# A change to a kernel

A Trainium2 kernel in raw Bass. Each change is traced through the code before it is run; then its result is given, and at the end why.

## The inputs

From the reference program:

~~~python
kernel_name = 'mk_prb_d2_jaxref_r8_5d6802'
~~~

The reference program's inputs, by name, type and shape:

~~~text
L0_attn_x: float32 [2, 512, 256]
L0_attn_rope_cache: float32 [512, 128]
L0_attn_position_ids: int32 [1, 512]
L0_attn_W_qkvz: float32 [256, 12288]
L0_attn_W_ba: float32 [256, 64]
L0_attn_conv_w: float32 [8192, 4]
L0_attn_dt_bias: float32 [32]
L0_attn_A_log: float32 [32]
L0_attn_norm_w: float32 [128]
L0_attn_W_out: float32 [4096, 256]
L0_ffn_w_gate_up: float32 [2048, 256]
L0_ffn_w_proj: float32 [256, 1024]
L1_attn_w_q: float32 [256, 256]
L1_attn_w_k: float32 [256, 64]
L1_attn_w_v: float32 [256, 64]
L1_attn_w_o: float32 [256, 256]
L1_attn_attn_norm_w: float32 [256]
L1_attn_moe_norm_w: float32 [256]
L1_attn_gate_w: float32 [256, 8]
L1_attn_w1: float32 [8, 256, 128]
L1_attn_w3: float32 [8, 256, 128]
L1_attn_w2: float32 [8, 128, 256]
L1_ffn_w1: float32 [1024, 256]
L1_ffn_b1: float32 [1024]
L1_ffn_w2: float32 [256, 1024]
L1_ffn_b2: float32 [256]
~~~

## The kernel

This version passes the check below. Parts that the changes do not touch are left out, as marked.

~~~python
from contextlib import ExitStack
import numpy as np
import concourse.bass as bass
from concourse import mybir
F32 = mybir.dt.float32
BF16 = mybir.dt.bfloat16
I32 = mybir.dt.int32
ALU = mybir.AluOpType
ACT = mybir.ActivationFunctionType
AX = mybir.AxisListType.X
P = 128
B, T, D = 2, 512, 256
KD = D // P
HK, VR, DH = 16, 2, 128
C = 64
NCH = T // C
BLK = (2 + VR) * DH
QKVZ = BLK + VR * DH
HC = VR * NCH
W = HK * VR * NCH
FF = 1024
LN_EPS, L2_EPS, RMS_EPS = 1e-5, 1e-6, 1e-6
NEG_EG, EG, KDEC, BETA, EL0, EL1 = range(6)
KINDS = 6
HEADS, KVH, HD = 16, 4, 16
REP = HEADS // KVH
SLOT = 32
TT = B * T // P
QT = T // P
EXPERTS = 8
Q_PARTS, K_PARTS = (0, 1, 0, 1, 2, 0), (0, 0, 1, 1, 0, 2)
SPLITS = len(Q_PARTS)
USED = SPLITS * HD
class Signal:
    def __init__(self, nc, name, per=1, unit=1):
        self.sem, self.per, self.unit = nc.alloc_semaphore(name, num=min(nc.free_semaphores)), per, unit
    def __call__(self, i=None, k=0):
        return self.sem, self.unit * (k * self.per + (self.per if i is None else i + 1))
def signals(nc, table):
    return {name: Signal(nc, name, abs(per), 1 if per > 0 else 16) for name, per in table.items()}
def stage_end(nc, made):
    ids = sorted(x.sem.num for x in made.values())
    assert ids == list(range(ids[0], ids[0] + len(ids)))
    nc.all_engine_barrier(sems_to_clear=range(ids[0], ids[-1] + 1))
    for x in made.values():
        nc.release_semaphore(x.sem)
class Chain:
    def __init__(self, engine, sig):
        self.engine, self.sig, self.n = engine, sig, 0
    def step(self, instruction):
        instruction.then_inc(self.sig.sem, 1)
        self.n += 1
        self.engine.wait_ge(self.sig.sem, self.n)
        return self.n - 1
def staged(nc, stage):
    return lambda n, shape, dt=F32: stage.enter_context(nc.sbuf_tensor(n, shape, dt))
def weave(*parts):
    live = {i: p for i, p in enumerate(parts) if p}
    at = dict.fromkeys(live, 0)
    while live:
        i = min(live, key=lambda x: live[x][2] + (at[x] + 0.5) / live[x][1] * (live[x][3] - live[x][2]))
        at[i] += 1
        if next(live[i][0], "end") == "end":
            assert at[i] == live[i][1], (live[i], at[i])
            del live[i]
def build(nc, known, a, out):
    bank, pair = psum(nc)
    sb = lambda n, shape, dt=F32: nc.alloc_sbuf_tensor(n, shape, dt)
    dram = lambda n, shape: nc.dram_tensor(n, shape, F32, kind="Internal").ap()
# ... lines 70 to 72 left out
    m["xT"] = sb("xT", [P, KD, NCH, P])
    m["tab"] = sb("tab", [P, HK, KINDS, VR, NCH])
    m["g"], m["gc"] = sb("g", [P, W]), sb("gc", [P, W])
    m["nw"], m["cwall"] = sb("nw", [P, 1]), sb("cwall", [P, (2 + VR) * HK, 4])
    m["stats"] = sb("bn", [P, NCH, 6]), sb("mv", [P, NCH, 2]), sb("rs", [P, 16])
    m["xT_d"] = dram("xT_d", [KD, P, B, T])
# ... lines 79 to 85 left out
    sb = staged(nc, outer)
# ... lines 87 to 108 left out
def psum(nc):
    pair = [nc.alloc_psum_tensor(f"banks{i}", [P, 2, 512], F32) for i in range(4)]
    return [pair[i // 2][:, i % 2, :] for i in range(8)], pair
def prep(nc, a, bank, sb, tmp, m):
# ... lines 113 to 116 left out
    con = lambda n, shape, dt=F32: nc.alloc_sbuf_tensor("c_" + n, shape, dt)
# ... lines 118 to 124 left out
    wba, xn = tmp("wba", [P, KD, 64]), tmp("xn", [P, NCH, D])
    dtb, alog = tmp("dtb", [P, HK * VR]), tmp("alog", [P, HK * VR])
    ta, tm, sp_ = (tmp(n, [P, W]) for n in ("ta", "tm", "sp"))
    four = lambda t: t[:, :].rearrange("p (k h n) -> p k h n", k=HK, h=VR)
    heads = lambda t: t[:, :].rearrange("p (k h) -> p k h", k=HK).unsqueeze(3).to_broadcast([P, HK, VR, NCH])
    ba = bank[2][:, :].rearrange("p (n k c) -> p k c n", n=NCH, k=HK)
    scratch = tab[:, :, :, :, :].rearrange("p k a h n -> p (k a h n)")
    part, col, *t = [scratch[:, i * P:(i + 1) * P].bitcast(I32) for i in range(8)]
    def on_sync(sp):
        for b in range(B):
            sp.dma_start(xa[b * C:(b + 1) * C, :, :], a["L0_attn_x"][b].rearrange("(n i) d -> i n d", i=C)).then_inc(s["px"].sem, 16)
        sp.wait_ge(*s["pxT"]())
        for b in range(B):
            for k in range(KD):
                sp.dma_start(m["xT_d"][k, :, b, :].rearrange("p (n i) -> p n i", i=C), xT[:, k, :, b * C:(b + 1) * C]).then_inc(s["pxTd"].sem, 16)
        sp.wait_ge(*s["pxTd"]())
    def on_gpsimd(pool):
        pool.iota(part[:, :], pattern=[[0, P]], base=0, channel_multiplier=1).then_inc(s["iota"].sem, 1)
        pool.iota(col[:, :], pattern=[[1, P]], base=0, channel_multiplier=0).then_inc(s["iota"].sem, 1)
        pool.wait_ge(*s["pln"](2))
        pool.wait_ge(s["const"].sem, n_const)
        pool.tensor_tensor(rs[:, 0:NCH], rs[:, 0:NCH], c["neghalf"][:, 0:NCH], ALU.pow).then_inc(s["prs"].sem, 1)
# ... lines 147 to 200 left out
        v.wait_ge(*s["pact"](3))
        gate.step(v.tensor_scalar(tab[:, :, NEG_EG, :, :], tab[:, :, EG, :, :], -1.0, None, ALU.mult))
        return ch.n
    def on_tensor(pe):
        pe.wait_ge(*s["pln"](3))
        pe.wait_ge(s["const"].sem, n_const)
        for n in range(NCH):
            if n >= 2:
                pe.wait_ge(*s["pxT"](n - 2))
            for k in range(KD):
                ins = pe.transpose(bank[n % 2][:, k * P:(k + 1) * P], xn[:, n, k * P:(k + 1) * P], c["ident"][:, :])
            ins.then_inc(s["pxTp"].sem, 1)
        pe.wait_ge(*s["pxT"]())
        pe.wait_ge(*s["pwba"]())
        for n in range(NCH):
            for k in range(KD):
                ins = pe.matmul(bank[2][:, n * 64:(n + 1) * 64], xT[:, k, n, :], wba[:, k, :], start=(k == 0), stop=(k == KD - 1))
        ins.then_inc(s["pba"].sem, 1)
        pe.wait_ge(*s["pgate"](5))
        pe.matmul(bank[2][:, 0:W], c["blktri"][:, :], g[:, :], start=True, stop=True)
        pe.matmul(bank[2][:, W:2 * W], c["same"][:, :], g[:, :], start=True, stop=True)
        for b in range(B):
            ins = pe.matmul(bank[3][:, b * W:(b + 1) * W], c["of"][b][:, :], g[:, :], start=True, stop=True)
        ins.then_inc(s["pgsum"].sem, 1)
    def on_scalar(act):
        act.dma_start(wba[:, :, :], a["L0_attn_W_ba"].rearrange("(k p) n -> p k n", p=P)).then_inc(s["pwba"].sem, 16)
        act.dma_start(m["cwall"][:, :, :], a["L0_attn_conv_w"].rearrange("(h p) j -> p h j", p=P)).then_inc(s["psmall"].sem, 16)
        act.dma_start(dtb[:, :], a["L0_attn_dt_bias"].partition_broadcast(P)).then_inc(s["psmall"].sem, 16)
        act.dma_start(alog[:, :], a["L0_attn_A_log"].partition_broadcast(P)).then_inc(s["psmall"].sem, 16)
        act.dma_start(m["nw"][:, :], a["L0_attn_norm_w"].rearrange("(p o) -> p o", o=1)).then_inc(s["psmall"].sem, 16)
        for n in range(NCH):
            act.wait_ge(*s["pxTp"](n))
            for k in range(KD):
                ins = act.copy(xT[:, k, n, :], bank[n % 2][:, k * P:(k + 1) * P])
            ins.then_inc(s["pxT"].sem, 1)
        act.wait_ge(*s["pba"]())
        act.activation(tab[:, :, BETA, :, :], ba[:, :, 0:VR, :], ACT.Sigmoid).then_inc(s["pact"].sem, 1)
        act.wait_ge(*s["pgate"](1))
        act.wait_ge(*s["psmall"]())
        act.activation(alog[:, :], alog[:, :], ACT.Exp)
        act.activation(tm[:, :], tm[:, :], ACT.Exp, scale=-1.0).then_inc(s["pact"].sem, 1)
        act.wait_ge(*s["pgate"](2))
        act.activation(sp_[:, :], tm[:, :], ACT.Ln).then_inc(s["pact"].sem, 1)
        act.wait_ge(*s["pgate"](7))
        act.activation(tab[:, :, KDEC, :, :], four(tm), ACT.Exp)
        act.activation(tab[:, :, EG, :, :], four(gc), ACT.Exp)
        for b, kind in ((0, EL0), (1, EL1)):
            ins = act.activation(tab[:, :, kind, :, :], bank[3][:, b * W:(b + 1) * W].rearrange("p (k h n) -> p k h n", k=HK, h=VR), ACT.Exp)
        ins.then_inc(s["pact"].sem, 1)
    n_const = on_vector(nc.vector)
    on_sync(nc.sync)
    on_gpsimd(nc.gpsimd)
    on_tensor(nc.tensor)
    on_scalar(nc.scalar)
    stage_end(nc, s)
    return c
PREP, REC, OUT = 40, 3 * NCH + 1, 4 + NCH
def gdn(nc, a, c, pair, bank, sb, dram, m):
    s = signals(nc, {
        "wqk": -2, "xsq": -2, "wv": -1, "xsv": -4, "wz": -1, "cm_out": -1, "blk": -8, "tu_out": -2, "base": -16, "wo": -1,
        "proj": 4, "Ep": 1, "Tp": 4, "KQ": 2, "zp": 4, "P2a_p": 2, "T16_p": 2, "U16_p": 2, "P2b_p": 1, "Ub_p": 1, "vT": 4,
        "KSp": 8, "TR": 8, "SUp": 8, "AV": 8, "oTp": 4, "wout": 4,
        "tap0": 4, "Y": 4, "Eexp": 1, "sqn": 4, "kT": 2, "z": 4, "P2a": 2, "UBlo": 1, "P2b": 1, "QSs": 8, "V2": 8, "V0": 8, "ssq": 8, "oT": 4,
        "gt": 1, "Esub": 1, "Emin": 1, "tap": 12, "norm": 5, "CM": 2, "sub": 31, "T16": 2, "U16": 2, "vn": 4, "UBhi": 1,
        "S0": 1, "R": 8, "S": 8, "o": 8, "ms": 1, "y": 4, "E": 1, "nrm": 1, "nEs": 1, "rq": 1, "zq": 1, "TU0": 2, "Sd": 8, "osz": 8, "rn": 1, "ogn": 2,
        "at0": 4, "tb0": 2})
    tab, g, gc, cw = m["tab"], m["g"], m["gc"], m["cwall"]
    xT, yacc = m["xT"], m["yacc"]
    two = lambda n, shape: [sb(f"{n}{i}", shape) for i in range(2)]
    wqk, wv = sb("wqk", [P, 2, KD, BLK]), sb("wv", [P, KD, BLK])
    wz, wo = sb("wz", [P, KD, VR * DH]), sb("wo", [P, VR, D])
    xs = sb("xs", [P, KD, 3, B, P])
    Yc = sb("Yc", [P, 2, B, T])
    Yqk, Yv = two("Yqk", [P, 2, NCH, B, C]), sb("Yv", [P, VR, NCH, B, C])
    kt, sq = two("kt", [P, NCH, DH]), sb("sq", [P, HC, C])
    nq, nk, nrm, rq, ink = (sb(n, [P, NCH]) for n in ("nq", "nk", "nrm", "rq", "ink"))
    skd, sk, nsk = two("skd", [P, VR, NCH]), sb("sk", [P, VR, NCH]), sb("nsk", [P, VR, NCH])
    vn, sz = two("vn", [P, NCH, VR, DH]), two("sz", [P, NCH, VR, DH])
    gt, E, CM = (sb(n, [P, VR, NCH, C]) for n in ("gt", "E", "CM"))
    AT, UB = two("AT", [P, VR, NCH, P]), two("UB", [P, HC, P])
    blk, tb, ub, tmp16 = (sb(n, [P, 16, 16]) for n in ("blk", "tb", "ub", "tmp16"))
    St, Sd = sb("St", [P, B, VR, DH]), sb("Sd", [P, B, VR, DH])
    R, QS, V0, V2 = (sb(n, [P, VR, DH]) for n in ("R", "QS", "V0", "V2"))
    og, ss, rn = two("og", [P, NCH, VR, DH]), two("ss", [P, HC]), two("rn", [P, HC])
    oT, junk = sb("oT", [P, VR, 2, P]), sb("junk", [P, VR, DH])
    cm_d, t_d, u_d = dram("cm_d", [P, HC, C]), dram("t_d", [P, 16, 16]), dram("u_d", [P, 16, 16])
    by_head = lambda t: t[:, :, :, :].rearrange("p h n i -> p (h n) i")
    Tn, U, P2, CMf = sq[:, :, :], by_head(E), by_head(gt), by_head(CM)
    P2b = gt[:, 0, :, :].rearrange("p n i -> p (n i)").rearrange("p (m i) -> p m i", i=32)
    Wq = a["L0_attn_W_qkvz"].rearrange("(k p) (h n) -> p k h n", p=P, n=QKVZ)
    Wo = a["L0_attn_W_out"].rearrange("(k h p) n -> p k h n", p=P, h=VR)
    of_head = lambda t, k: t[:, k * HC:(k + 1) * HC]
    six = lambda t: t.unsqueeze(2).to_broadcast([P, HC, C])
    rows_of = lambda mask, n=HC: c[mask][:, :].unsqueeze(1).to_broadcast([P, n, C])
    conv_w = lambda k, t: cw[:, (k, k + HK, k * VR + 2 * HK, k * VR + 2 * HK + 1)[t], :]
    pR, pV, pS = bank[5], bank[6], (bank[7][:, 0:256], bank[6][:, 256:512])
    chunks = lambda b_: b_.rearrange("p (m i) -> p m i", i=C)
    def sp_load_qk(sp, k):
        if k:
            sp.wait_ge(*s["proj"](1, k - 1))
        sp.dma_start(wqk[:, 0, :, :], Wq[:, :, k // 4, 0:BLK]).then_inc(s["wqk"].sem, 16)
        sp.dma_start(wqk[:, 1, :, :], Wq[:, :, k // 4 + 4, 0:BLK]).then_inc(s["wqk"].sem, 16)
        for b in range(B):
            sp.dma_start(xs[:, :, 0, b, :], m["xT_d"][:, :, b, (k % 4) * P:(k % 4 + 1) * P].rearrange("k p t -> p k t")).then_inc(s["xsq"].sem, 16)
    def sp_load_v(sp, k):
        if k:
            sp.wait_ge(*s["proj"](3, k - 1))
            sp.wait_ge(*s["zp"](3, k - 1))
        sp.dma_start(wv[:, :, :], Wq[:, :, k // 2 + 8, 0:BLK]).then_inc(s["wv"].sem, 16)
        for b in range(B):
            for v in range(VR):
                t0 = (k % 2) * 2 * P + v * P
                sp.dma_start(xs[:, :, 1 + v, b, :], m["xT_d"][:, :, b, t0:t0 + P].rearrange("k p t -> p k t")).then_inc(s["xsv"].sem, 16)
        sp.dma_start(wz[:, :, :], Wq[:, :, k, BLK:QKVZ]).then_inc(s["wz"].sem, 16)
    def sp_prepare(sp, k):
        for _ in range(6):
            yield
        if k + 1 < HK:
            sp_load_qk(sp, k + 1)
        for _ in range(12):
            yield
        sp.wait_ge(*s["CM"](1, k))
        sp.dma_start(cm_d, by_head(CM)).then_inc(s["cm_out"].sem, 16)
        sp.wait_ge(*s["cm_out"](0, k))
        if k:
            sp.wait_ge(*s["sub"](30, k - 1))
        for i in range(8):
            b, q = divmod(i, 4)
            r0 = b * C + q * 16
            sp.dma_start(blk[i * 16:(i + 1) * 16, :, :], cm_d[r0:r0 + 16, :, q * 16:(q + 1) * 16].rearrange("j m i -> m j i")).then_inc(s["blk"].sem, 16)
        for _ in range(7):
            yield
        sp.wait_ge(*s["sub"](30, k))
        sp.dma_start(t_d, tb[:, :, :]).then_inc(s["tu_out"].sem, 16)
        sp.dma_start(u_d, ub[:, :, :]).then_inc(s["tu_out"].sem, 16)
        sp.wait_ge(*s["tu_out"](1, k))
        sp.wait_ge(*s["TU0"](1, k))
        for i in range(8):
            b, q = divmod(i, 4)
            r0 = b * C + q * 16
            for dst, own in ((Tn, t_d), (U, u_d)):
                sp.dma_start(dst[r0:r0 + 16, :, q * 16:(q + 1) * 16], own[i * 16:(i + 1) * 16, :, :].rearrange("m i c -> i m c")).then_inc(s["base"].sem, 16)
        if k + 1 < HK:
            sp_load_v(sp, k + 1)
        for _ in range(14):
            yield
    def sp_finish(sp, k):
        if k:
            sp.wait_ge(*s["wout"](3, k - 1))
        sp.dma_start(wo[:, :, :], Wo[:, k, :, :]).then_inc(s["wo"].sem, 16)
        for _ in range(OUT - 1):
            yield
    def pe_project(pe, k, t):
        x_at, wt = (0, wqk[:, t, :, :]) if t < 2 else (t - 1, wv[:, :, :])
        pe.wait_ge(*(s["wqk"](1, k) if t < 2 else s["wv"](0, k)))
        pe.wait_ge(*(s["xsq"](1, k) if t < 2 else s["xsv"](3, k)))
        if t == 0 and k:
            pe.wait_ge(*s["vn"](3, k - 1))
        elif t == 1:
            pe.wait_ge(*s["Esub"](0, k))
        elif t == 2:
            pe.wait_ge(*s["sqn"](1, k))
        elif t == 3:
            pe.wait_ge(*s["CM"](1, k))
            pe.wait_ge(*s["sqn"](3, k))
        for b in range(B):
            for d in range(KD):
                ins = pe.matmul(pair[t % 2][:, b, :], xs[:, d, x_at, b, :], wt[:, d, :], start=(d == 0), stop=(d == KD - 1))
        ins.then_inc(s["proj"].sem, 1)
    def pe_z(pe, k, r):
        pe.wait_ge(*s["wz"](0, k))
        pe.wait_ge(*(s["z"](r - 1, k) if r else s["CM"](0, k)))
        for u in range(2):
            for d in range(KD):
                ins = pe.matmul(bank[4][:, u * 256:(u + 1) * 256], xT[:, d, 2 * r + u, :], wz[:, d, :], start=(d == 0), stop=(d == KD - 1))
        ins.then_inc(s["zp"].sem, 1)
    def pe_by_token(pe, k, t):
        pe.wait_ge(*s["Y"](t, k))
        pe.wait_ge(*s["tap"](3 * t + 2, k))
        for half in range(2):
            for u in range(4):
                ins = pe.transpose(bank[2 * t + half][:, u * P:(u + 1) * P], Yqk[k % 2][:, t, half * 4 + u, :, :].rearrange("p b i -> p (b i)"), c["ident"][:, :])
            ins.then_inc(s["Tp"].sem, 1)
    def pe_scores(pe, k, half):
        for u in range(4):
            n = half * 4 + u
            for b in range(B):
                ins = pe.matmul(bank[(4, 3)[half]][b * C:(b + 1) * C, u * P:(u + 1) * P], Yqk[k % 2][:, 1, n, b, :], Yqk[k % 2][:, 0:2, n, b, :], start=True, stop=True)
        ins.then_inc(s["KQ"].sem, 1)
    def pe_turn_v(pe, k, r):
        if r == 0:
            pe.wait_ge(*s["Y"](3, k))
            pe.wait_ge(*s["tap"](11, k))
        if r >= 2:
            pe.wait_ge(*s["vn"](r - 2, k))
        for u in range(2):
            for h in range(VR):
                ins = pe.transpose(bank[r % 2][:, (2 * u + h) * P:(2 * u + h + 1) * P], Yv[:, h, 2 * r + u, :, :].rearrange("p b i -> p (b i)"), c["ident"][:, :])
        ins.then_inc(s["vT"].sem, 1)
    def pe_pairs(pe, signal, lhs, rhs, r):
        for j in range(8):
            for b in range(B):
                bp = slice(b * C, (b + 1) * C)
                ins = pe.matmul(bank[2 + r][bp, j * C:(j + 1) * C], lhs[bp, r * 8 + j, :], rhs[bp, r * 8 + j, :], start=True, stop=True)
        ins.then_inc(s[signal].sem, 1)
    def pe_prepare(pe, k):
        pe_project(pe, k, 0)
        yield
        yield
        pe.wait_ge(*s["gt"](0, k))
        if k:
            pe.wait_ge(*s["UBhi"](0, k - 1))
        for h in range(VR):
            ins = pe.matmul(bank[2 + h], c["same"][:, :], gt[:, h, :, :], start=True, stop=True)
        ins.then_inc(s["Ep"].sem, 1)
        for _ in range(3):
            yield
        pe_project(pe, k, 1)
        yield
        pe_by_token(pe, k, 0)
# ... lines 421 to 470 left out
        yield
        pe_turn_v(pe, k, 3)
        yield
        pe.wait_ge(*s["U16"](1, k))
        for i in range(HC):
            for b in range(B):
                lo = b * C
                ins = pe.matmul(bank[2][lo + 32:lo + 64, i * 32:(i + 1) * 32], CMf[lo:lo + 32, i, 32:64], Tn[lo:lo + 32, i, 0:32], start=True, stop=True)
        ins.then_inc(s["P2b_p"].sem, 1)
        yield
        pe.wait_ge(*s["P2b"](0, k))
        for i in range(HC):
            for b in range(B):
                lo, hi = b * C, b * C + 32
                ins = pe.matmul(bank[3][lo:lo + 32, i * 32:(i + 1) * 32], P2b[hi:hi + 32, i, :], U[hi:hi + 32, i, 32:64], start=True, stop=True)
        ins.then_inc(s["Ub_p"].sem, 1)
        yield
    def pe_recur(pe, k):
        Y, U_, A_, K_ = Yqk[k % 2], UB[k % 2], AT[k % 2], kt[k % 2]
        pe.wait_ge(*s["UBhi"](0, k))
        pe.wait_ge(*s["UBlo"](0, k))
        pe.wait_ge(*s["S0"](0, k))
        for n in range(NCH):
            if n:
                pe.wait_ge(*s["S"](n - 1, k))
                pe.wait_ge(*s["o"](n - 1, k))
            elif k:
                pe.wait_ge(*s["o"](7, k - 1))
            for t, at in ((1, 0), (0, 256)):
                for b in range(B):
                    ins = pe.matmul(pR[b * C:(b + 1) * C, at:at + 256], Y[:, t, n, b, :], St[:, b, :, :], start=True, stop=True)
            ins.then_inc(s["KSp"].sem, 1)
            yield
            pe.wait_ge(*s["R"](n, k))
            if n or k:
                pe.wait_ge(*s["V0"](8 * k + n - 1))
            for h in range(VR):
                ins = pe.matmul(pV[:, h * DH:(h + 1) * DH], U_[:, h * NCH + n, :], R[:, h, :], start=True, stop=True)
            ins.then_inc(s["TR"].sem, 1)
            yield
            pe.wait_ge(*s["V0"](n, k))
            for b in range(B):
                bp = slice(b * C, (b + 1) * C)
                ins = pe.matmul(pS[b], K_[bp, n, :], V2[bp, :, :], start=True, stop=True)
            ins.then_inc(s["SUp"].sem, 1)
            pe.wait_ge(*s["QSs"](n, k))
            for h in range(VR):
                ins = pe.matmul(pR[:, h * DH:(h + 1) * DH], A_[:, h, n, :], V0[:, h, :], start=True, stop=True)
            ins.then_inc(s["AV"].sem, 1)
            yield
    def pe_finish(pe, k):
        yield
        yield
        yield
        pe.wait_ge(*s["wo"](0, k))
        pe.wait_ge(*s["z"](3, min(k + 2, HK - 1)))
        for r in range(NCH // 2):
            pe.wait_ge(*s["ogn"](r // 2, k))
            if r:
                pe.wait_ge(*s["y"](r - 1, k))
            elif k:
                pe.wait_ge(*s["y"](3, k - 1))
            for h in range(VR):
                for u in range(2):
                    ins = pe.transpose(bank[4][:, (2 * h + u) * P:(2 * h + u + 1) * P], og[k % 2][:, 2 * r + u, h, :], c["ident"][:, :])
            ins.then_inc(s["oTp"].sem, 1)
            yield
            pe.wait_ge(*s["oT"](r, k))
            for u in range(2):
                for h in range(VR):
                    ins = pe.matmul(bank[4][:, u * 256:(u + 1) * 256], oT[:, h, u, :], wo[:, h, :], start=(h == 0), stop=(h == VR - 1))
            ins.then_inc(s["wout"].sem, 1)
            yield
    def act_first_tap(act, k, t):
        act.wait_ge(*s["proj"](t, k))
        if t >= 2:
            act.wait_ge(*s["Y"](t - 2, k))
        act.activation(Yc[:, t % 2, :, :], pair[t % 2][:, :, :], ACT.Copy, scale=conv_w(k, t)[:, 3:4]).then_inc(s["tap0"].sem, 1)
    def act_silu(act, k, t):
        act.wait_ge(*s["tap"](3 * t + 2, k))
        if t == 0 and k >= 2:
            act.wait_ge(*s["KSp"](7, k - 2))
        if t == 2 and k:
            act.wait_ge(*s["vT"](3, k - 1))
        dst = Yqk[k % 2][:, t] if t < 2 else Yv[:, t - 2]
        for b in range(B):
            ins = act.activation(dst[:, :, b, :], Yc[:, t % 2, b, :].rearrange("p (n i) -> p n i", i=C), ACT.Silu)
        ins.then_inc(s["Y"].sem, 1)
    def act_squares(act, k, t, half):
        act.wait_ge(*s["Tp"](2 * t + half, k))
        if t == 0 and half == 0 and k:
            act.wait_ge(*s["rq"](0, k - 1))
            act.wait_ge(*s["P2b_p"](0, k - 1))
        elif t:
            act.wait_ge(*s["sqn"](half, k))
        for u in range(4):
            n = half * 4 + u
            ins = act.activation(sq[:, 2 * n:2 * n + 2, :].rearrange("p m i -> p (m i)"), bank[2 * t + half][:, u * P:(u + 1) * P], ACT.Square, accum_out=(nq, nk)[t][:, n:n + 1])
        ins.then_inc(s["sqn"].sem, 1)
    def act_z(act, k, r):
        act.wait_ge(*s["zp"](r, k))
        if r == 0 and k >= 2:
            act.wait_ge(*s["osz"](7, k - 2))
        act.activation(sz[k % 2][:, 2 * r:2 * r + 2, :, :], bank[4].rearrange("p (n h d) -> p n h d", n=2, h=VR), ACT.Silu).then_inc(s["z"].sem, 1)
    def act_prepare(act, k):
        yield
        act_first_tap(act, k, 0)
        for _ in range(4):
            yield
        act_silu(act, k, 0)
        yield
        act_first_tap(act, k, 1)
        act.wait_ge(*s["Emin"](0, k))
        act.activation(by_head(E), by_head(E), ACT.Exp).then_inc(s["Eexp"].sem, 1)
        yield
        act_squares(act, k, 0, 0)
        yield
        act_squares(act, k, 0, 1)
        yield
        yield
        act_silu(act, k, 1)
        yield
        yield
        act_squares(act, k, 1, 0)
        yield
        act_squares(act, k, 1, 1)
        yield
        if k >= 2:
            act.wait_ge(*s["SUp"](7, k - 2))
        for half in range(2):
            act.copy(kt[k % 2][:, half * 4:half * 4 + 4, :], bank[2 + half].rearrange("p (n d) -> p n d", d=DH)).then_inc(s["kT"].sem, 1)
        for _ in range(5):
            yield
        act_first_tap(act, k, 2)
        yield
        act_z(act, k, 0)
        yield
        act_first_tap(act, k, 3)
        yield
        yield
        act_z(act, k, 1)
# ... lines 612 to 641 left out
    def act_squared(act, k, n):
        act.wait_ge(*s["osz"](n, k))
        if n or k:
            act.wait_ge(*s["ssq"](8 * k + n - 1))
        for h in range(VR):
            ins = act.activation(junk[:, h, :], og[k % 2][:, n, h, :], ACT.Square, accum_out=ss[k % 2][:, n * VR + h:n * VR + h + 1])
        ins.then_inc(s["ssq"].sem, 1)
    def act_recur(act, k):
# ... lines 650 to 652 left out
        for n in range(NCH):
# ... lines 654 to 657 left out
            for h in range(VR):
                ins = act.activation(QS[:, h, :], pR[:, 256 + h * DH:256 + (h + 1) * DH], ACT.Copy, scale=tab[:, k, EG, h, n:n + 1])
            ins.then_inc(s["QSs"].sem, 1)
            act.wait_ge(*s["TR"](n, k))
            if n or k:
                act.wait_ge(*s["AV"](8 * k + n - 1))
            for h in range(VR):
                ins = act.activation(V2[:, h, :], pV[:, h * DH:(h + 1) * DH], ACT.Copy, scale=skd[k % 2][:, h, n:n + 1])
            ins.then_inc(s["V2"].sem, 1)
            act.copy(V0[:, :, :], pV[:, 0:256].rearrange("p (h d) -> p h d", h=VR)).then_inc(s["V0"].sem, 1)
# ... lines 668 to 672 left out
    def act_finish(act, k):
        yield
        yield
        yield
        for r in range(NCH // 2):
            act.wait_ge(*s["oTp"](r, k))
            if r or k:
                act.wait_ge(*s["wout"](4 * k + r - 1))
            act.activation(oT[:, :, :, :], bank[4].rearrange("p (h n t) -> p h n t", h=VR, n=2), ACT.Copy, scale=m["nw"][:, 0:1]).then_inc(s["oT"].sem, 1)
            yield
            yield
    def v_taps(v, k, t, js):
        for j in js:
            v.wait_ge(*(s["tap0"](t, k) if j == 1 else s["tap"](3 * t + j - 2, k)))
            y = Yc[:, t % 2, :, j:T]
            v.scalar_tensor_tensor(y, pair[t % 2][:, :, 0:T - j], conv_w(k, t)[:, 3 - j:4 - j], y, ALU.mult, ALU.add).then_inc(s["tap"].sem, 1)
    def v_decayed(v, k, half):
        src = bank[(4, 3)[half]].rearrange("p (n t i) -> p n t i", t=2, i=C)
        v.wait_ge(*s["KQ"](half, k))
        rows = slice(half * 4, half * 4 + 4)
        for h in range(VR):
            v.tensor_tensor(CM[:, h, rows, :], src[:, :, 1, :], E[:, h, rows, :], ALU.mult)
            for b in range(B):
                bp = slice(b * C, (b + 1) * C)
                ins = v.tensor_tensor(AT[k % 2][bp, h, rows, bp], src[bp, :, 0, :], E[bp, h, rows, :], ALU.mult)
        ins.then_inc(s["CM"].sem, 1)
    def v_substitute(v, k, rows):
        for i in rows:
            t3 = tmp16[:, 0:i, 0:i]
            v.tensor_tensor(t3, blk[:, 0:i, i].unsqueeze(1).to_broadcast([P, i, i]), tb[:, 0:i, 0:i].rearrange("p j c -> p c j"), ALU.mult).then_inc(s["sub"].sem, 1)
            v.wait_ge(*s["sub"](2 * i - 2, k))
            v.tensor_reduce(tb[:, i, 0:i], t3, AX, ALU.add).then_inc(s["sub"].sem, 1)
            v.wait_ge(*s["sub"](2 * i - 1, k))
    def v_masked(v, k, name, dst, mask, r):
        v.wait_ge(*s[name + "_p"](r, k))
        v.copy_predicated(dst[:, r * 8:r * 8 + 8, :], rows_of(mask, 8), chunks(bank[2 + r])).then_inc(s[name].sem, 1)
    def v_scale(v, k, r):
        v.wait_ge(*s["vT"](r, k))
        if r == 0:
            v.wait_ge(*s["nrm"](0, k))
            if k >= 2:
                v.wait_ge(*s["R"](7, k - 2))
        v.tensor_tensor(vn[k % 2][:, 2 * r:2 * r + 2, :, :].rearrange("p n h d -> p n (h d)"), bank[r % 2].rearrange("p (n e) -> p n e", n=2),
                        nrm[:, 2 * r:2 * r + 2].unsqueeze(2).to_broadcast([P, 2, VR * DH]), ALU.mult).then_inc(s["vn"].sem, 1)
    def v_prepare(v, k):
        yield
# ... lines 719 to 743 left out
        v.wait_ge(*s["sqn"](3, k))
        v.tensor_scalar(nq[:, :], nq[:, :], L2_EPS, float(DH), ALU.add, ALU.mult)
        v.tensor_scalar(nk[:, :], nk[:, :], L2_EPS, None, ALU.add).then_inc(s["norm"].sem, 1)
        yield
# ... lines 748 to 815 left out
    def v_recur(v, k):
# ... lines 817 to 822 left out
        for n in range(NCH):
# ... lines 824 to 826 left out
            for h in range(VR):
                ins = v.scalar_tensor_tensor(R[:, h, :], pR[:, h * DH:(h + 1) * DH], tab[:, k, NEG_EG, h, n:n + 1], vn[k % 2][:, n, h, :], ALU.mult, ALU.add)
            ins.then_inc(s["R"].sem, 1)
            yield
# ... lines 831 to 840 left out
    def v_finish(v, k):
        v.wait_ge(*s["ssq"](7, k))
        v.tensor_scalar(ss[k % 2][:, :], ss[k % 2][:, :], 1.0 / DH, RMS_EPS, ALU.mult, ALU.add).then_inc(s["ms"].sem, 1)
        yield
        yield
        yield
        for r in range(NCH // 2):
            yield
            v.wait_ge(*s["wout"](r, k))
            ya = yacc[:, 2 * r:2 * r + 2, :].rearrange("p n d -> p (n d)")
            v.tensor_tensor(ya, ya, bank[4], ALU.add).then_inc(s["y"].sem, 1)
            yield
    def pool_prepare(pool, k):
# ... lines 854 to 881 left out
        pool.wait_ge(*s["rq"](0, k))
        pool.tensor_tensor(zf, zf, rq[:, :].unsqueeze(2).to_broadcast([P, NCH, VR * DH]), ALU.mult).then_inc(s["zq"].sem, 1)
        for _ in range(13):
            yield
    def pool_osz(pool, k, n):
        pool.wait_ge(*s["o"](n, k))
        pool.tensor_tensor(og[k % 2][:, n, :, :], og[k % 2][:, n, :, :], sz[k % 2][:, n, :, :], ALU.mult).then_inc(s["osz"].sem, 1)
    def pool_recur(pool, k):
        pool.wait_ge(*s["zq"](0, k))
        for n in range(NCH):
# ... lines 892 to 895 left out
            for b in range(B):
                ins = pool.tensor_tensor(Sd[:, b, :, :], St[:, b, :, :], tab[:, k, EL0 + b, :, n].unsqueeze(2).to_broadcast([P, VR, DH]), ALU.mult)
            ins.then_inc(s["Sd"].sem, 1)
            if n:
# ... lines 900 to 904 left out
    def pool_finish(pool, k):
        pool.wait_ge(*s["ms"](0, k))
        pool.tensor_tensor(rn[k % 2][:, :], ss[k % 2][:, :], c["neghalf"][:, 0:HC], ALU.pow).then_inc(s["rn"].sem, 1)
        yield
        pool.wait_ge(*s["rn"](0, k))
        ogr = og[k % 2][:, :, :, :].rearrange("p n h d -> p (n h) d")
        for half in range(2):
            rows = slice(half * NCH, (half + 1) * NCH)
            pool.tensor_tensor(ogr[:, rows, :], ogr[:, rows, :], rn[k % 2][:, rows].unsqueeze(2).to_broadcast([P, NCH, DH]), ALU.mult).then_inc(s["ogn"].sem, 1)
            yield
        for _ in range(NCH):
            yield
    def sp_recur(sp, k):
        for _ in range(REC - 1):
            yield
    def turns(engine, prepare, recur, finish):
        for k in range(-1, HK + 1):
            weave((recur(engine, k), REC, 0.03, 1.0) if 0 <= k < HK else None,
                  (prepare(engine, k + 1), PREP, 0.0, 1.0) if k + 1 < HK else None,
                  (finish(engine, k - 1), OUT, 0.66, 1.0) if k >= 1 else None)
    def on_sync(sp):
        sp_load_qk(sp, 0)
        sp_load_v(sp, 0)
        turns(sp, sp_prepare, sp_recur, sp_finish)
    def on_vector(v):
        v.memset(tb[:, :, :], 0.0).then_inc(s["tb0"].sem, 1)
        v.wait_ge(*s["tb0"](0))
        for i in range(16):
            ins = v.memset(tb[:, i, i:i + 1], 1.0)
        ins.then_inc(s["tb0"].sem, 1)
        v.wait_ge(*s["tb0"](1))
        v.wait_ge(*s["at0"]())
        turns(v, v_prepare, v_recur, v_finish)
    def on_gpsimd(pool):
        for i in range(2):
            pool.memset(AT[i][:, :, :, :], 0.0).then_inc(s["at0"].sem, 1)
            pool.memset(UB[i][:, :, :], 0.0).then_inc(s["at0"].sem, 1)
        turns(pool, pool_prepare, pool_recur, pool_finish)
    def on_scalar(act):
        act.wait_ge(*s["at0"]())
        turns(act, act_prepare, act_recur, act_finish)
    def on_tensor(pe):
        turns(pe, pe_prepare, pe_recur, pe_finish)
# ... lines 948 to 953 left out
ROUNDS = TT // 2
def ffn_signals(nc, name, gated):
    return signals(nc, {f"{name}_{n}": per for n, per in
                        {"xs": 2, "hid": 8 if gated else 4, "act": 4, "biased": 4, "h": 4, "mid": 2, "tr": 4, "hT": 4, "down": 2, "add": 2, "ms": 2, "r": 2}.items()})
def ffn_copies(pool, s, name, xs, xT, i, u, n_hid):
    if i:
        pool.wait_ge(*s[f"{name}_hid"](n_hid * u + n_hid - 1, i - 1))
    pool.tensor_copy(xs[u][:, :, :], xT[:, :, 2 * i + u, :]).then_inc(s[f"{name}_xs"].sem, 1)
def ffn_hidden(pe, s, name, bk, xs, w1, i, u, n_hid):
    pe.wait_ge(*s[f"{name}_xs"](u, i))
    if i:
        pe.wait_ge(*s[f"{name}_add"](u, i - 1))
    for q in range(n_hid):
        for k in range(KD):
            ins = pe.matmul(bk[q][:, :], xs[u][:, k, :], w1[:, k, q * 512:(q + 1) * 512], start=(k == 0), stop=(k == KD - 1))
        ins.then_inc(s[f"{name}_hid"].sem, 1)
def ffn_leave(pe, s, name, c, bk, src, hT, w2, i, u):
    pe.wait_ge(*s[f"{name}_mid"](u, i))
    for q in range(2):
        for v in range(4):
            j = q * 4 + v
            ins = pe.transpose(bk[q][:, v * P:(v + 1) * P], src[:, j * P:(j + 1) * P], c["ident"][:, :])
        ins.then_inc(s[f"{name}_tr"].sem, 1)
    for j in range(8):
        if j % 4 == 0:
            pe.wait_ge(*s[f"{name}_hT"](2 * u + j // 4, i))
        ins = pe.matmul(bk[2][:, 0:D], hT[:, j, :], w2[:, j, :], start=(j == 0), stop=(j == 7))
    ins.then_inc(s[f"{name}_down"].sem, 1)
def ffn_turned(act, s, name, bk, hT, i, u):
    for q in range(2):
        act.wait_ge(*s[f"{name}_tr"](2 * u + q, i))
        if q == 0 and i:
            act.wait_ge(*s[f"{name}_down"](u, i - 1))
        act.copy(hT[:, q * 4:(q + 1) * 4, :], bk[q][:, :].rearrange("p (v t) -> p v t", v=4)).then_inc(s[f"{name}_hT"].sem, 1)
def ffn_silu(act, s, name, bk, hs, i, u):
    for q in range(2):
        act.wait_ge(*s[f"{name}_hid"](4 * u + q, i))
        if i:
            act.wait_ge(*s[f"{name}_h"](2 * u + 1, i - 1))
        act.activation(hs[:, q * 512:(q + 1) * 512], bk[q][:, :], ACT.Silu).then_inc(s[f"{name}_act"].sem, 1)
def ffn_gated(v, s, name, bk, hs, h, i, u):
    for q in range(2):
        v.wait_ge(*s[f"{name}_act"](2 * u + q, i))
        v.wait_ge(*s[f"{name}_hid"](4 * u + q + 2, i))
        if i:
            v.wait_ge(*s[f"{name}_tr"](2 * u + 1, i - 1))
        v.tensor_tensor(h[:, q * 512:(q + 1) * 512], hs[:, q * 512:(q + 1) * 512], bk[q + 2][:, :], ALU.mult).then_inc(s[f"{name}_h"].sem, 1)
def ffn_added(v, s, name, bk, yacc, i, u):
    v.wait_ge(*s[f"{name}_down"](u, i))
    y = yacc[:, 2 * i + u, :]
    v.tensor_tensor(y, y, bk[2][:, 0:D], ALU.add).then_inc(s[f"{name}_add"].sem, 1)
def pe_transposed(pe, s, tag, c, bank, groups):
    for r, (ins8, _) in enumerate(groups):
        if r >= 2:
            pe.wait_ge(*s[tag + "_e"](r - 2))
        for u, src in enumerate(ins8):
            ins = pe.transpose(bank[r % 2].bitcast(BF16)[:, u * P:(u + 1) * P], src, c["identb"][:, :])
        ins.then_inc(s[tag + "_t"].sem, 1)
def act_transposed(act, s, tag, bank, groups):
    for r, (_, out) in enumerate(groups):
        act.wait_ge(*s[tag + "_t"](r))
        act.copy(out, bank[r % 2].bitcast(BF16).rearrange("p (u t) -> p u t", u=8)).then_inc(s[tag + "_e"].sem, 1)
# ... lines 1016 to 1034 left out
    def on_sync(sp):
        sp.dma_start(wf[:, 0:16, :], a["L0_ffn_w_gate_up"].rearrange("(t p) d -> p t d", p=P)).then_inc(s["f0w"].sem, 16)
        for t in range(2):
            sp.dma_start(wf[:, 16 + 4 * t:20 + 4 * t, :].rearrange("p u d -> p (u d)"), a["L0_ffn_w_proj"][t * P:(t + 1) * P, :]).then_inc(s["f0w"].sem, 16)
# ... lines 1039 to 1075 left out
    def on_tensor(pe):
        pe.wait_ge(*s["f0q"](10))
        pe_transposed(pe, s, "f0", c, bank, groups)
        pe.wait_ge(*s["f0_e"]())
        for i in range(ROUNDS):
            for u in range(2):
                ffn_hidden(pe, s, "f0", banks[u], xs, w1, i, u, 4)
            for u in range(2):
                ffn_leave(pe, s, "f0", c, banks[u], buf[u][1], buf[u][2], w2, i, u)
    def on_gpsimd(pool):
        for i in range(ROUNDS):
            for u in range(2):
                ffn_copies(pool, s, "f0", xs, m["xT"], i, u, 4)
            for u in range(2):
                pool.wait_ge(*s["f0_ms"](u, i))
                if i:
                    pool.wait_ge(*s["f0_add"](u, i - 1))
                pool.tensor_tensor(rt[:, u:u + 1], ssq[:, u:u + 1], c["neghalf"][:, 0:1], ALU.pow).then_inc(s["f0_r"].sem, 1)
# ... lines 1094 to 1099 left out
def shape_constants():
    inv = 1.0 / 10000.0 ** (np.arange(HD // 2, dtype=np.float32) / np.float32(HD // 2))
    ang = np.arange(T, dtype=np.float32)[:, None] * inv[None, :].astype(np.float32)
    return {"rope_cos": np.cos(ang).astype(np.float32), "rope_sin": np.sin(ang).astype(np.float32)}
def pe_turned(pe, s, tag, c, bank, src, after=None):
    for t in range(TT):
        if t >= 2:
            pe.wait_ge(*s[tag + "_e"](t - 2))
        for k in range(KD):
            ins = pe.transpose(bank[t % 2][:, k * P:(k + 1) * P], src[:, t, k * P:(k + 1) * P], c["ident"][:, :])
        ins.then_inc(s[tag + "_t"].sem, 1)
def act_turned(act, s, tag, bank, dst, scale=None):
    for t in range(TT):
        act.wait_ge(*s[tag + "_t"](t))
        for k in range(KD):
            pt = bank[t % 2][:, k * P:(k + 1) * P]
            ins = act.copy(dst[:, k, t, :], pt) if scale is None else act.activation(dst[:, k, t, :], pt, ACT.Copy, scale=scale[:, k:k + 1])
        ins.then_inc(s[tag + "_e"].sem, 1)
def v_rms(v, s, tag, x, sq, r):
    v.wait_ge(*s[tag + "_sq"]())
    v.tensor_reduce(r[:, 0:TT], sq[:, :, :], AX, ALU.add).then_inc(s[tag + "_ms"].sem, 1)
    v.wait_ge(*s[tag + "_ms"](0))
    v.tensor_scalar(r[:, 0:TT], r[:, 0:TT], 1.0 / D, LN_EPS, ALU.mult, ALU.add).then_inc(s[tag + "_ms"].sem, 1)
    v.wait_ge(*s[tag + "_r"]())
    for i in range(TT):
        ins = v.tensor_scalar(sq[:, i, :], x[:, i, :], r[:, i:i + 1], None, ALU.mult)
    ins.then_inc(s[tag + "_x"].sem, 1)
def pool_rms(pool, s, tag, x, sq, r, c):
    pool.tensor_tensor(sq[:, :, :], x[:, :, :], x[:, :, :], ALU.mult).then_inc(s[tag + "_sq"].sem, 1)
    pool.wait_ge(*s[tag + "_ms"](1))
    pool.tensor_tensor(r[:, 0:TT], r[:, 0:TT], c["neghalf"][:, 0:TT], ALU.pow).then_inc(s[tag + "_r"].sem, 1)
def layer1_in(nc, a, c, bank, am, m):
# ... lines 1132 to 1135 left out
    bn, mv, rs = m["stats"]
    wqkv, wo = am("wqkv", [P, KD, D + 2 * KVH * HD]), am("l1_wo", [P, KD, D])
    cos, sin = am("cos", [P, QT, HD // 2]), am("sin", [P, QT, HD // 2])
    an, mn, b2, gw = am("an", [P, KD]), am("mn", [P, KD]), am("b2", [P, D]), am("gw", [P, KD, EXPERTS])
# ... lines 1140 to 1147 left out
    def on_sync(sp):
        sp.dma_start(xa[:, :, :], m["x1_d"].rearrange("b (q p) d -> p (b q) d", p=P)).then_inc(s["l1x"].sem, 16)
        for name, c0, c1 in (("w_q", 0, D), ("w_k", D, D + KVH * HD), ("w_v", D + KVH * HD, D + 2 * KVH * HD)):
            sp.dma_start(wqkv[:, :, c0:c1], a["L1_attn_" + name].rearrange("(k p) n -> p k n", p=P)).then_inc(s["l1w"].sem, 16)
        sp.wait_ge(*s["l1wo"]())
        sp.wait_ge(*s["l1gw"]())
    def on_scalar(act):
# ... lines 1155 to 1159 left out
        act.dma_start(b2[:, :], a["L1_ffn_b2"].partition_broadcast(P)).then_inc(s["l1s"].sem, 16)
        act.dma_start(wo[:, :, :], a["L1_attn_w_o"].rearrange("(k p) n -> p k n", p=P)).then_inc(s["l1wo"].sem, 16)
        act.dma_start(gw[:, :, :], a["L1_attn_gate_w"].rearrange("(k p) n -> p k n", p=P)).then_inc(s["l1gw"].sem, 16)
        act_turned(act, s, "xT", bank, xT)
# ... lines 1164 to 1172 left out
    def on_vector(v):
# ... lines 1174 to 1189 left out
        for t in range(TT):
            v.wait_ge(*s["qkv"](t))
            if t:
                v.wait_ge(*s["rope"](t - 1))
            both = bank[4 + t % 2][:, 0:(HEADS + KVH) * HD].rearrange("p (h e two) -> p h e two", e=HD // 2, two=2)
            cs = cos[:, t % QT, :].unsqueeze(1).to_broadcast([P, HEADS + KVH, HD // 2])
            sn = sin[:, t % QT, :].unsqueeze(1).to_broadcast([P, HEADS + KVH, HD // 2])
# ... lines 1197 to 1263 left out
    stage_end(nc, s)
    return {"qb": qb, "qs": qs, "kT": kT, "vp": vp, "by_query": by_query, "by_key": by_key, "wo": wo, "mn": mn, "b2": b2, "gw": gw, "hx": hx, "r8": r8}
def attention(nc, c, pair, bank, am, m, t_):
    s = signals(nc, {"qs": 1, "qTt": 8, "qTe": 8, "sc": 16, "mx": 16, "nm": 6, "e": 16, "ex": 16, "pv": 8, "oTe": 2, "oTt": 2, "rec": 2, "on": 2})
    qb, qs, kT, vp, by_query, by_key = (t_[n] for n in ("qb", "qs", "kT", "vp", "by_query", "by_key"))
    qT = am("qT", [P, KVH, TT, P], BF16)
    mx, nm = am("mx", [P, TT, KVH]), am("nm", [P, TT, KVH])
    pt, oT = am("ptile", [P, 2, KVH, T]), am("l1_oT", [P, T])
    rec, ao = am("rec", [P, QT, KVH]), am("ao", [P, TT, REP, KVH, HD])
    t_["ao"] = ao
    def on_gpsimd(pool):
        for j in range(REP):
            if j:
                pool.wait_ge(*s["qTt"](7, j - 1))
            for i, part in enumerate(Q_PARTS):
                ins = pool.tensor_copy(qs[:, :, :, i * HD:(i + 1) * HD], qb[:, part, :, j * KVH * HD:(j + 1) * KVH * HD].rearrange("p t (g e) -> p t g e", g=KVH))
            ins.then_inc(s["qs"].sem, 1)
    def pe_turn_q(pe, j, go):
        for g in range(KVH):
            if g >= 2 or go:
                pe.wait_ge(*s["qTe"](4 * go + g - 2, j))
            for t in range(TT):
                ins = pe.transpose(bank[4 + g % 2].bitcast(BF16)[:, t * P:(t + 1) * P], qs[:, t, g, :], c["identb"][:, :])
            ins.then_inc(s["qTt"].sem, 1)
    def pe_values(pe, j, t):
        b, kt = divmod(t, QT)
        for g in range(KVH):
            if g % 2 == 0:
                pe.wait_ge(*s["ex"](2 * t + g // 2, j))
            ins = pe.matmul(bank[6 + b][g * SLOT:(g + 1) * SLOT, kt * P:T], vp[:, t, g, :], pt[:, t % 2, g, 0:T - kt * P],
                            start=(kt == 0), stop=(kt == QT - 1), skip_group_check=True)
        ins.then_inc(s["pv"].sem, 1)
    def pe_leave(pe, j, b):
        pe.wait_ge(*s["oTe"](b, j))
        if b:
            pe.wait_ge(*s["on"](0, j))
        else:
            pe.wait_ge(*s["qTe"](7, j))
        for u in range(QT):
            ins = pe.transpose(bank[5][:, u * P:(u + 1) * P], oT[:, u * P:(u + 1) * P], c["ident"][:, :])
        ins.then_inc(s["oTt"].sem, 1)
    def on_tensor(pe):
        for j in range(REP):
# ... lines 1307 to 1326 left out
            for b in range(B):
                for kt in range(QT):
                    t = b * QT + kt
                    width = T - kt * P
                    for gp in range(2):
# ... lines 1332 to 1338 left out
                        ins.then_inc(s["e"].sem, 1)
                    if kt == 0 and j:
                        pe.wait_ge(*s["oTe"](b, j - 1))
                    if t:
                        pe_values(pe, j, t - 1)
                    if kt == 0 and b:
                        pe_leave(pe, j, 0)
            pe_values(pe, j, TT - 1)
            pe_leave(pe, j, 1)
    def act_leave(act, j, b):
        act.wait_ge(*s["pv"]((b + 1) * QT - 1, j))
        if b or j:
            act.wait_ge(*s["oTt"](2 * j + b - 1))
        act.copy(oT[:, :], bank[6 + b][:, :]).then_inc(s["oTe"].sem, 1)
    def on_scalar(act):
        for j in range(REP):
# ... lines 1355 to 1397 left out
                v.tensor_tensor(ao[:, b * QT:(b + 1) * QT, j, :, :], o4[:, :, :, 0:HD], rec[:, :, :].unsqueeze(3).to_broadcast([P, QT, KVH, HD]), ALU.mult).then_inc(s["on"].sem, 1)
# ... lines 1399 to 1403 left out
def layer1_mid(nc, c, bank, am, m, t_):
    s = signals(nc, {"aon": 1, "ao_t": TT, "ao_e": TT, "wo_": TT, "xm": TT, "y0": 1, "mr_sq": 1, "mr_ms": 2, "mr_r": 1, "mr_x": 1, "mT_t": TT, "mT_e": TT,
                     "gate": 1, "bf": 2, "gt_": 20, "g3": 1})
    xa, xn, hT, yacc, sc = m["xa"], m["xn"], m["hT"], m["yacc"], m["gates"]
    wo, gw, mn, b2, hx, r8, ao = (t_[n] for n in ("wo", "gw", "mn", "b2", "hx", "r8", "ao"))
    aon = am("aon", [P, TT, D])
    lg, sel, red = am("lg", [P, TT, EXPERTS]), am("sel", [P, TT, EXPERTS]), am("red", [P, TT])
    cmp1, cmp2 = am("cmp1", [P, TT, EXPERTS, EXPERTS]), am("cmp2", [P, TT, EXPERTS, EXPERTS])
    before = am("before", [P, EXPERTS, EXPERTS])
    NE = TT * EXPERTS
# ... lines 1414 to 1428 left out
    def on_tensor(pe):
        pe.wait_ge(*s["aon"]())
        pe_turned(pe, s, "ao", c, bank, aon)
        for t in range(TT):
# ... lines 1433 to 1435 left out
            for k in range(KD):
                ins = pe.matmul(bank[2 + t % 2][:, 0:D], hT[:, k, t, :], wo[:, k, :], start=(k == 0), stop=(k == KD - 1))
            ins.then_inc(s["wo_"].sem, 1)
        pe.wait_ge(*s["mr_x"]())
# ... lines 1440 to 1445 left out
    def on_scalar(act):
        act_turned(act, s, "ao", bank, hT)
        act.wait_ge(*s["wo_"]())
        act_turned(act, s, "mT", bank, hT, mn)
        act.wait_ge(*s["gt_"](2))
        act.activation(sc[:, :, :], lg[:, :, :], ACT.Exp).then_inc(s["g3"].sem, 1)
# ... lines 1452 to 1486 left out
    def on_sync(sp):
        for k in range(KD):
            for i, name in enumerate(("w1", "w3")):
                sp.dma_start(w13[:, k, i, :, :], a["L1_attn_" + name][:, k * P:(k + 1) * P, :].rearrange("e p i -> p e i")).then_inc(s["mw13"].sem, 16)
        sp.dma_start(w2[:, :, :], a["L1_attn_w2"].rearrange("e p d -> p e d")).then_inc(s["mw2"].sem, 16)
    def on_tensor(pe):
        pe.wait_ge(*s["mw13"]())
        pe.wait_ge(*s["mw2"]())
        for i in range(ROUNDS):
            for u in range(2):
                ffn_hidden(pe, s, "mo", banks[u], xs, w1, i, u, 4)
            for u in range(2):
                ffn_leave(pe, s, "mo", c, banks[u], buf[u][1], buf[u][2], w2, i, u)
    def on_scalar(act):
        for i in range(ROUNDS):
            for u in range(2):
                ffn_silu(act, s, "mo", banks[u], buf[u][0], i, u)
            for u in range(2):
                ffn_turned(act, s, "mo", banks[u], buf[u][2], i, u)
    def on_vector(v):
        for i in range(ROUNDS):
            for u in range(2):
                ffn_gated(v, s, "mo", banks[u], buf[u][0], buf[u][1], i, u)
            for u in range(2):
                ffn_added(v, s, "mo", banks[u], m["yacc"], i, u)
    def on_gpsimd(pool):
        for i in range(ROUNDS):
            for u in range(2):
                ffn_copies(pool, s, "mo", xs, m["hT"], i, u, 4)
            for u in range(2):
                pool.wait_ge(*s["mo_h"](2 * u + 1, i))
                h8 = buf[u][1][:, :].rearrange("p (e n) -> p e n", e=EXPERTS)
                pool.tensor_tensor(h8, h8, m["gates"][:, 2 * i + u, :].unsqueeze(2).to_broadcast([P, EXPERTS, P]), ALU.mult).then_inc(s["mo_mid"].sem, 1)
# ... lines 1520 to 1537 left out
    def on_sync(sp):
        sp.dma_start(wf[0].rearrange("p (t d) -> p t d", d=D), a["L1_ffn_w1"].rearrange("(t p) d -> p t d", p=P)).then_inc(s["f1w1"].sem, 16)
        sp.dma_start(wf[1].rearrange("p (t f) -> p t f", t=2), a["L1_ffn_w2"].rearrange("(t p) f -> p t f", p=P)).then_inc(s["f1w2"].sem, 16)
    def on_gpsimd(pool):
        pool.memset(ones[:, :], 1.0).then_inc(s["ones"].sem, 1)
        for i in range(ROUNDS):
            for u in range(2):
                ffn_copies(pool, s, "f1", xs, m["xT"], i, u, 2)
# ... lines 1546 to 1569 left out
    def on_scalar(act):
        act.dma_start(b1[:, :], a["L1_ffn_b1"].partition_broadcast(P)).then_inc(s["f1b"].sem, 16)
        act_transposed(act, s, "f1", bank, groups)
        for i in range(ROUNDS):
            for u in range(2):
                for q in range(2):
                    act.wait_ge(*s["f1_biased"](2 * u + q, i))
                    part = buf[u][0][:, q * 512:(q + 1) * 512]
                    ins = act.activation(part, part, ACT.Gelu)
                ins.then_inc(s["f1_mid"].sem, 1)
            for u in range(2):
                ffn_turned(act, s, "f1", banks[u], buf[u][2], i, u)
    def on_tensor(pe):
        pe.wait_ge(*s["ones"]())
        pe.wait_ge(*s["f1abs"]())
        pe.matmul(bank[0][:, 0:2], ones[:, :], s2[:, 0:2], start=True, stop=True).then_inc(s["f1sum"].sem, 1)
        pe.wait_ge(*s["f1q"](3))
        pe_transposed(pe, s, "f1", c, bank, groups)
        pe.wait_ge(*s["f1_e"]())
        for i in range(ROUNDS):
            for u in range(2):
                ffn_hidden(pe, s, "f1", banks[u], xs, w1T, i, u, 2)
            for u in range(2):
                ffn_leave(pe, s, "f1", c, banks[u], buf[u][0], buf[u][2], w2T, i, u)
# ... lines 1594 to 1599 left out
_INS = ["L0_attn_x", "L0_attn_W_qkvz", "L0_attn_W_ba", "L0_attn_conv_w", "L0_attn_dt_bias", "L0_attn_A_log",
# ... lines 1601 to 1603 left out
def kernel(**inputs):
# ... lines 1605 to 1608 left out
    def program(known):
        nc = _bacc.Bacc("TRN2", target_bir_lowering=False, num_devices=1)
        args = {n[3:]: nc.dram_tensor(n, v.shape, mybir.dt.from_np(v.dtype), kind="ExternalInput").ap() for n, v in arrays.items()}
        out = nc.dram_tensor("out", (B, T, D), F32, kind="ExternalOutput").ap()
        return nc, build(nc, known, args, out)
# ... lines 1614 to 1618 left out
~~~

## The check

Each version is built for the chip and then run in the instruction-level simulator with its race detector on. The run must end, and the outputs must be finite and agree with the reference within bounds. A version can fail by a data race, a semaphore race, a deadlock, NaN or inf, wrong values, a read of memory that it has not written, or a refusal by the build. The simulator fills memory that was never written with NaN and refuses most reads of bytes that still belong to an earlier tile. The race detector takes semaphore waits and drains, with what follows from them, as order. Queue order serves between TensorE's matmuls and transposes, except in the row-tile case below; on another engine it does not order a compute instruction's write after an earlier compute instruction's read, whatever the distance. It also counts as data races, when nothing orders them, two engines on one PSUM bank and 32-partition quadrant, reads included; two matmuls from different row tiles of one tiling mode into one bank and quadrant; and two Pool instructions in which different Q7 cores both read or both write the same 16 partitions, the cores being counted from each operand's start partition. A wait on an engine's compute instruction covers its earlier compute instructions. Most reads of SBUF or PSUM bytes last written under another tensor's name are refused, padding included.

## Change 1, to the kernel above

~~~diff
--- before.py
+++ after.py
@@ -268,7 +268,7 @@
     xT, yacc = m["xT"], m["yacc"]
     two = lambda n, shape: [sb(f"{n}{i}", shape) for i in range(2)]
     wqk, wv = sb("wqk", [P, 2, KD, BLK]), sb("wv", [P, KD, BLK])
-    wz, wo = sb("wz", [P, KD, VR * DH]), sb("wo", [P, VR, D])
+    wz, wo = sb("wz", [P, KD, VR * DH]), two("wo", [P, VR, D])
     xs = sb("xs", [P, KD, 3, B, P])
     Yc = sb("Yc", [P, 2, B, T])
     Yqk, Yv = two("Yqk", [P, 2, NCH, B, C]), sb("Yv", [P, VR, NCH, B, C])
@@ -302,6 +302,12 @@
         sp.dma_start(wqk[:, 1, :, :], Wq[:, :, k // 4 + 4, 0:BLK]).then_inc(s["wqk"].sem, 16)
         for b in range(B):
             sp.dma_start(xs[:, :, 0, b, :], m["xT_d"][:, :, b, (k % 4) * P:(k % 4 + 1) * P].rearrange("k p t -> p k t")).then_inc(s["xsq"].sem, 16)
+        if k >= 2:
+            sp_load_out(sp, k - 2)
+    def sp_load_out(sp, k):
+        if k >= 2:
+            sp.wait_ge(*s["wout"](3, k - 2))
+        sp.dma_start(wo[k % 2][:, :, :], Wo[:, k, :, :]).then_inc(s["wo"].sem, 16)
     def sp_load_v(sp, k):
         if k:
             sp.wait_ge(*s["proj"](3, k - 1))
@@ -345,9 +351,8 @@
         for _ in range(14):
             yield
     def sp_finish(sp, k):
-        if k:
-            sp.wait_ge(*s["wout"](3, k - 1))
-        sp.dma_start(wo[:, :, :], Wo[:, k, :, :]).then_inc(s["wo"].sem, 16)
+        if k >= HK - 3 and k < HK - 1:
+            sp_load_out(sp, k + 1)
         for _ in range(OUT - 1):
             yield
     def pe_project(pe, k, t):
@@ -538,7 +543,7 @@
             pe.wait_ge(*s["oT"](r, k))
             for u in range(2):
                 for h in range(VR):
-                    ins = pe.matmul(bank[4][:, u * 256:(u + 1) * 256], oT[:, h, u, :], wo[:, h, :], start=(h == 0), stop=(h == VR - 1))
+                    ins = pe.matmul(bank[4][:, u * 256:(u + 1) * 256], oT[:, h, u, :], wo[k % 2][:, h, :], start=(h == 0), stop=(h == VR - 1))
             ins.then_inc(s["wout"].sem, 1)
             yield
     def act_first_tap(act, k, t):
~~~

### Trace

1. The diff, hunk by hunk.
 - `wz, wo = sb(...), two("wo", [P, VR, D])`: one SBUF tensor becomes `wo0` and `wo1`, 2·256·4 = 2048 B per partition each.
 - `sp_load_qk`: for k >= 2 it ends with `sp_load_out(sp, k - 2)`.
 - New `sp_load_out`: for k >= 2 it waits on `wout(3, k - 2)`, then DMAs `Wo[:, k]` into `wo[k % 2]` and adds 16 to semaphore `wo`.
 - `sp_finish`: the wait on `wout(3, k - 1)` and the load are removed. For k = 13 and 14 it calls `sp_load_out(sp, k + 1)`.
 - `pe_finish`: the matmul reads `wo[k % 2][:, h, :]`. It touches `bank[4]` as before.

2. Names, shapes and space. `two` returns a list of two tensors, and both the DMA and the matmul index `wo[k % 2]` before slicing. Each has shape [P, VR, D], which matches `Wo[:, k, :, :]` with its (k h p) split. `wo0` and `wo1` differ from `l1_wo`, the only other printed name of this kind. `sp_load_out` is defined after `sp_load_qk` in the same function, but is called only once both exist. The growth is 2048 B per partition. The total cannot be formed because allocations are left out, and the growth is small.

3. Is every weight slice loaded exactly once and in order? `sp_load_qk(sp, 0)` runs before the turns and loads no output weight. `sp_prepare(j)` calls `sp_load_qk(j + 1)` while j + 1 < 16. Values j + 1 = 2..15 give output loads 0..13. `sp_finish(13)` gives 14 and `sp_finish(14)` gives 15. That is sixteen loads in ascending order, with a final count of 256. `Signal` "wo" has per = 1 and unit = 16, so `s["wo"](0, k)` is 16(k + 1), and 256 for k = 15. The counts agree.

4. Can a load be issued too late, or the waits form a cycle? Turn q weaves recur(q), prepare(q + 1) and finish(q - 1). Load m for m <= 13 sits in prepare(m + 1), so in turn m after six yields of 40. PE needs it in finish(m), turn m + 1. Its guard `wout(3, m - 2)` is signalled in finish(m - 2), turn m - 1. Loads 14 and 15 sit in turns 14 and 15 at about 0.66, guarded by `wout(3, 12)` and `wout(3, 13)` from turns 13 and 14. They are consumed in turns 15 and 16. Each wait looks back to an earlier turn, so no cycle arises.

5. Can a load overwrite weights still being read? Load 2 writes `wo[0]`, last read by the finish(0) matmuls. `s["wout"](3, 0)` is 4, reached only after the fourth round's matmuls of k = 0. For load 15 the guard is `wout(3, 13)` = 56, which covers every read of `wo[1]` for k = 13. This write-after-read closes with `sp.wait_ge(*s["wout"](3, k - 2))`.

6. Does the wait on the shared semaphore still identify its DMA? PE does `pe.wait_ge(*s["wo"](0, k))`. For k = 0 this asks for 16. In the code before, load 1 was preceded by the wait `wout(3, 0)`. PE signals that only after passing `wo` >= 16, so load 1 could not be issued until load 0 had landed. The new code removes that wait, and load 1 has none of its own since `if k >= 2` is false.

7. Does some other wait on SP order load 0's completion before load 1? SP's sequence is as follows.
 - Turn 0: load 0 is issued inside `sp_load_qk(2)`. SP then waits on `CM`, `cm_out`, `sub`, `tu_out`, `TU0`, and `proj(3)` and `zp(3)` for the v load.
 - Turn 1: `sp_load_qk(3)` waits on `proj(1, 2)`, then issues load 1.
 None of those signals is produced after a wait on `wo`. The only printed wait on `wo` is PE's in `pe_finish`. `cm_out` and `tu_out` count other DMAs, and the Trainium skill's DMA page states that two DMAs through one engine or queue are not ordered, and that completion is not FIFO per issuing engine.

8. Could `proj(1, 2)` come after PE's wait on `wo` for k = 0? PE's turn 1 weaves pe_prepare(2) over 0.0 to 1.0 and pe_finish(0) from 0.66. `pe_project(pe, k, 1)` comes after two and three yields, so in the sixth piece, near 5.5/40 = 0.14. `pe_finish(0)` reaches its wait after three of its 12 pieces, past 0.66. So `proj(1, 2)` is signalled well before PE passes 16, and load 1 may be issued while load 0 has not been seen to land.

9. What values can the semaphore take? With both in flight, load 0 may have contributed 15 and load 1 one or more, giving 16. PE passes and reads `wo[0]` incomplete. The Trainium skill's DMA page describes exactly this: two in-flight DMAs sharing one semaphore can satisfy the earlier wait with the later one's engine completions, and each in-flight slot needs its own semaphore.

10. A middle trip and the last. Load 7 is guarded by `wout(3, 5)` = 24, which proves that load 5 landed. Load 6 is awaited by PE as 112 in turn 7's finish, after load 7 is issued near 0.16 of that turn. Load 15 waits on `wout(3, 13)` = 56, proving load 13 only, while load 14's wait of 240 occurs in that same turn's finish. The fault recurs for all sixteen loads but the last, whose 256 needs everything.

11. Are the neighbouring DMA signals of the same form? `wqk` and `xsq` are reissued only after `proj(1, k - 1)`, whose matmuls followed full-count waits. `wv`, `xsv` and `wz` follow `proj(3, k - 1)` and `zp(3, k - 1)`. These remain ordered and are not touched.

12. Weighing. Slots, counts, guards against overwriting, and turn order all hold. In time, load m has most of a turn to finish, so simulated values would probably be right and no deadlock appears. The race detector goes by order rather than luck: the wait `wo` >= 16(k + 1) can be met by increments of DMA k and DMA k + 1, which nothing orders. The unordered read of `wo[k % 2]` follows from the same hole, as a secondary data-race form. The forecast is a semaphore race on `wo`, first at load 0 against load 1.

Verdict before the run: it fails with a semaphore race (chance of passing: 7 in 100).

### Result

The version failed with a semaphore race.

~~~text
SemaphoreRace: PE (I-16314) waits for semaphore $109 wo >= 240, which can be met by SP (I-1040) (incremented it to 240) and also by SP (I-1042) (incremented it to 256): on hardware the wait may pass after either.
~~~

## Trying a fix

Steps 9 and 10 found this fault. I-1040 is load 14 and I-1042 load 15 on `wo` ($109); PE's 240 is `s["wo"](0, 14)`. The repair must order load 15's increments after load 14's; a wait in `sp_load_out` does so for every pair.

~~~diff
--- before.py
+++ after.py
@@ -306,4 +306,6 @@
             sp_load_out(sp, k - 2)
     def sp_load_out(sp, k):
+        if k:
+            sp.wait_ge(*s["wo"](0, k - 1))
         if k >= 2:
             sp.wait_ge(*s["wout"](3, k - 2))
~~~

Load k is now issued only after `wo` reaches 16k, so its increments follow all those that PE's wait for load k - 1 counts. The buffers and the guard `wout(3, k - 2)` stay. The new wait depends only on SP's own earlier DMA, so it closes no cycle, and it adds no semaphore or space. What remains is a second fault that the first one hid, which seems unlikely. Chance of passing: 93 in 100.

The patched version passed the check.

The run confirms that one wait removes the race; the patched version was not run on a chip. It cures the fault and keeps both buffers. It gives up having load 15 in flight beside load 14; for earlier pairs the wait is likely redundant. A semaphore for each buffer would keep that overlap. So "must" in the try is too strict: that, or issuing load 15 after PE's own wait for 240, would also do. "Steps 9 and 10 found this fault" is too wide: step 9 names loads 0 and 1, and step 10 names 14 and 15.

## Why change 1 failed

The rule is from the DMA page: of two DMAs in flight on one semaphore, the later one's engines can fill the earlier one's wait. Before the change, `wout(3, k - 1)` protected the load, because PE signals it after its own `wo` wait. A chip could read `wo[0]` incomplete in the failing version, though load 14 has a head start; this was not run on one.

The trace in hindsight. Step 7 is false in letting `cm_out` order nothing because it and `tu_out` "count other DMAs". The DMA page says that each engine's increment lands only after all its earlier writes. Both transfers have 128 outer partitions, so likely k = 16, and SP's full `cm_out` wait after load 0 covers it.

Step 9's "load 0 may have contributed 15" therefore falls, and so does step 8's "load 1 may be issued while load 0 has not been seen to land".

Step 10's "recurs for all sixteen loads but the last" is false: only load 14 against 15 lacks such a wait. Turn 15 has no prepare, and turn 14's `cm_out` and `tu_out` waits come before load 14 (about 0.46 and 0.64 against 0.67).

Step 12's "first at load 0 against load 1" is false: the message names 240 and 256, and its "which nothing orders" holds for that pair alone. Its secondary unordered read of `wo[k % 2]` is closed in the patched version by the added wait.

To carry over. When loads share one completion semaphore, whatever their buffers, check for each pair of which a wait counts the earlier one but not the later one that the later one is issued only after that wait has passed or the earlier one's increments have landed, or give each load in flight a semaphore of its own. Look above all where a stage drops out, as the prepare stage and its waits do in the last turns here.
